# A change to a kernel

A Trainium2 kernel in raw Bass. Each change is traced through the code before it is run; then its result is given, and at the end why.

## The reference

~~~python
import numpy as np
import jax
import jax.numpy as jnp
def _softmax(x, axis=-1):
    return jax.nn.softmax(x, axis=axis)
def _gelu(x):
    return jax.nn.gelu(x, approximate=True)
def _silu(x):
    return jax.nn.silu(x)
def _sigmoid(x):
    return jax.nn.sigmoid(x)
def _layernorm(x, axis=-1, eps=1e-05):
    m = jnp.mean(x, axis=axis, keepdims=True)
    v = jnp.var(x, axis=axis, keepdims=True)
    return (x - m) / jnp.sqrt(v + eps)
def _scatter_add(tgt, idx, src, axis=0):
    return tgt.at[idx].add(src)
def _segment_sum(src, seg, n):
    return jax.ops.segment_sum(src, seg, n)
kernel_name = 'mk_gnn_preln_d1_gnn_r8_57709c'
def setup_inputs(seed: int=0):
    np.random.seed(seed)
    _w = jnp.asarray
    def _rec_inputs():
        import jax
        import jax.numpy as jnp
        _gk = jax.random.key(seed)
        x = -0.0003713 + 1 * jax.random.normal(jax.random.fold_in(_gk, 1), (12500, 128), jnp.float32)
        src = jax.random.randint(jax.random.fold_in(_gk, 2), (200000,), 0, 12500, jnp.int32)
        dst = jax.random.randint(jax.random.fold_in(_gk, 3), (200000,), 0, 12500, jnp.int32)
        _o = jnp.argsort(dst, stable=True)
        src = src[_o]
        dst = dst[_o]
        return (x, src, dst)
    x, src, dst = _rec_inputs()
    def _L0_gnn_setup():
        import jax, jax.numpy as jnp
        import numpy as np
        N, E, D, H = (12500, 75000, 128, 512)
        key = jax.random.key(seed)
        ks = jax.random.split(key, 9)
        s = 0.05
        return {'z': jax.random.normal(ks[0], (N, D), dtype=jnp.float32), 'edge_index': jax.random.randint(ks[1], (2, E), 0, N, dtype=jnp.int64), 'Wg': jax.random.normal(ks[2], (D, D), dtype=jnp.float32) * s, 'Ws': jax.random.normal(ks[3], (D, D), dtype=jnp.float32) * s, 'bg': jnp.zeros((D,), dtype=jnp.float32), 'W1': jax.random.normal(ks[4], (D, H), dtype=jnp.float32) * s, 'b1': jnp.zeros((H,), dtype=jnp.float32), 'W2': jax.random.normal(ks[5], (H, H), dtype=jnp.float32) * s, 'b2': jnp.zeros((H,), dtype=jnp.float32), 'W3': jax.random.normal(ks[6], (H, D), dtype=jnp.float32) * s, 'b3': jnp.zeros((D,), dtype=jnp.float32)}
    _L0_gnn_all = _L0_gnn_setup()
    _L0_gnn_in = {k: v for k, v in _L0_gnn_all.items() if k in ('Wg', 'Ws', 'bg', 'W1', 'b1', 'W2', 'b2', 'W3', 'b3')}
    del _L0_gnn_all
    return {'x': x, 'src': src, 'dst': dst, 'L0_gnn_Wg': _L0_gnn_in['Wg'], 'L0_gnn_Ws': _L0_gnn_in['Ws'], 'L0_gnn_bg': _L0_gnn_in['bg'], 'L0_gnn_W1': _L0_gnn_in['W1'], 'L0_gnn_b1': _L0_gnn_in['b1'], 'L0_gnn_W2': _L0_gnn_in['W2'], 'L0_gnn_b2': _L0_gnn_in['b2'], 'L0_gnn_W3': _L0_gnn_in['W3'], 'L0_gnn_b3': _L0_gnn_in['b3']}
def reference(x, src, dst, L0_gnn_Wg, L0_gnn_Ws, L0_gnn_bg, L0_gnn_W1, L0_gnn_b1, L0_gnn_W2, L0_gnn_b2, L0_gnn_W3, L0_gnn_b3):
    import jax
    import jax.numpy as jnp
    def _L0_gnn_ref(z, edge_index, Wg, Ws, bg, W1, b1, W2, b2, W3, b3):
        import jax, jax.numpy as jnp
        import numpy as np
        N, E, D, H = (12500, 75000, 128, 512)
        src, dst = (edge_index[0], edge_index[1])
        n = z.shape[0]
        msgs = z[src]
        agg = jax.ops.segment_sum(msgs, dst, num_segments=n)
        deg = jax.ops.segment_sum(jnp.ones((src.shape[0],), z.dtype), dst, num_segments=n)
        agg = agg / jnp.maximum(deg, 1.0)[:, None]
        h = jax.nn.relu(agg @ Wg + z @ Ws + bg)
        h = jnp.tanh(h @ W1 + b1)
        h = jnp.tanh(h @ W2 + b2)
        return h @ W3 + b3
    edge_index = jnp.stack([src, dst])
    h = jnp.maximum(_layernorm(x, axis=-1), 0.0)
    x = x + _L0_gnn_ref(h, edge_index, L0_gnn_Wg, L0_gnn_Ws, L0_gnn_bg, L0_gnn_W1, L0_gnn_b1, L0_gnn_W2, L0_gnn_b2, L0_gnn_W3, L0_gnn_b3)
    return x
_drawn_inputs = setup_inputs
def setup_inputs(seed=0):
    import zlib
    import numpy as np
    out = dict(_drawn_inputs(seed))
    spreads = {'L0_gnn_bg': (0.0, 0.1),
     'L0_gnn_b1': (0.0, 0.1),
     'L0_gnn_b2': (0.0, 0.1),
     'L0_gnn_b3': (0.0, 0.1)}
    factors = {}
    for name, (base, spread) in spreads.items():
        noise = np.random.default_rng([zlib.crc32(name.encode()), seed]).standard_normal(out[name].shape)
        drawn = base * np.exp(spread * noise) if base else spread * noise
        out[name] = jnp.asarray(drawn.astype(out[name].dtype))
    for name, factor in factors.items():
        out[name] = (out[name] * factor).astype(out[name].dtype)
    return out
~~~

## The kernel

This version passes the check below. Parts that the changes do not touch are left out, as marked.

~~~python
from contextlib import ExitStack
import numpy as np
import concourse.bass as bass
from concourse import mybir
ALU = mybir.AluOpType
ACT = mybir.ActivationFunctionType
AX = mybir.AxisListType
F32 = mybir.dt.float32
F16 = mybir.dt.float16
I32 = mybir.dt.int32
P = 128
ROWS = 16
DVE_ROWS = 4
GT = 8
RG = 8
RING = RG * GT
RW = 258
RAWG = 8
OWN = 4
BLK = 256
SUB = 128
W = 19
REACH = 21
PB = 32
PERIOD_STEPS = (4, 4, 2, 4, 4, 2, 4, 2, 4, 4, 2, 4, 2, 4, 2, 4, 4)
UT = 36
UCH = 4
CT = UT // UCH
PIECE = 6
# ... lines 30 to 36 stand in the diff
RAW_STEPS = ((0, 1, 2), (1, 2, 3, 4), (3, 4, 5, 6), (5, 6, 7), (7,))
RAW_PAIRS = [(s, g) for s, groups in enumerate(RAW_STEPS) for g in groups]
MIXED_TILES = {3: 4, 4: W}
def at(eng, sem, value):
    if not isinstance(value, int) or value > 0:
        eng.wait_ge(sem, value)
def wait_alone(eng, sem, value, passed):
    eng.wait_ge(sem, value)
    eng.sem_inc(passed)
def gnn_program(nc, x, src, dst, Wg, Ws, bg, W1, b1, W2, b2, W3, b3, out):
    N, D = x.shape
    E = src.shape[0]
    H = W1.shape[1]
    HC = H // P
    NT = BLK // P
    TILES = -(-E // P)
    BLOCKS = -(-N // BLK)
    SUBS = BLOCKS * NT
    UNITS = BLOCKS - PB
    STEPS = PB * NT
    GROUPS = 2 * STEPS + 1
# ... lines 58 to 62 left out
    IC = -(-TILES // P)
# ... lines 64 to 66 left out
    TB = -(-IC // 4)
    PAD_FROM = FULLQ // 32 * 32
    RAWT = RAWG * GT
    OFF = 2 * N
# ... lines 71 to 76 stand in the diff
    UT0 = PB * BLK * E // (N * P) - 20
    UC = IC * P - UT0
# ... lines 79 to 83 left out
    def window_first(s):
        return 16 * s - 16
    def is_unit(m):
        return m >= PB
    PERIODS, ORDER = [], [0, 1, 2]
    for n, count in enumerate(PERIOD_STEPS):
        s0 = PERIODS[-1][0][-1] + 1 if PERIODS else 8
        blocks = [s0 // 2 - 1] + [PB + n - 1] * (n > 0) + [s0 // 2] * (count == 4)
# ... lines 92 to 95 left out
    PLACE = {m: k for k, m in enumerate(ORDER)}
    assert sorted(ORDER) == list(range(BLOCKS))
    with ExitStack() as ctx:
        def sb(name, shape, dt):
            return ctx.enter_context(nc.sbuf_tensor(name, shape, dt))
        def sem(name):
            return ctx.enter_context(nc.semaphore(name))
        table = nc.dram_tensor("h_table", (N, 2 * D), F16, kind="Internal").ap()
# ... lines 104 to 116 left out
        iota = sb("iota", [P, BLK], F32)
# ... lines 118 to 121 left out
        base_tab = sb("base_tab", [P, SUBS], F32)
        first_row = sb("first_row", [1, SUBS], F32)
        iota16 = sb("iota16", [P, P], F16)
# ... lines 125 to 131 stand in the diff
        ring = sb("ring", [P, RING * RW], F16)
        ring_tiles = ring[:].rearrange("p (t w) -> p t w", w=RW)
# ... lines 134 to 137 left out
        idx_all = sb("idx_all", [P, IC * P], I32)
        dst_all = sb("dst_all", [P, IC * P], F32)
# ... lines 140 to 142 left out
        reach_row = dense[0:1, 2 * GT * P:2 * GT * P + SUBS]
# ... lines 144 to 150 stand in the diff
        weight = sb("weight", [P, 2], F32)
# ... lines 152 to 156 left out
        mean_rows = sb("mean_rows", [P, MEAN_BUFS + NT, D], F32)
        group_all = sb("group_all", [P, UC], F16)
# ... lines 159 to 165 stand in the diff
        general = sb("general", [1, 1], I32)
        xin = sb("xin", [P, CHUNKS * ROWS + RR, D], F32)
# ... lines 168 to 189 stand in the diff
        split = [arena[:, k * SPLIT:(k + 1) * SPLIT].bitcast(I32) for k in range(8)]
        A_EARLY = 2 * RAWG * GT * D
# ... lines 192 to 213 left out
        banks = ctx.enter_context(nc.psum_tensor("banks", [P, 8, 512], F32))
# ... lines 215 to 224 left out
        l3_ps = [banks[:, 4 + c % 2, (c // 2) * BLK:(c // 2 + 1) * BLK] for c in range(HC)]
        raw_rel_ps = banks[:, 7, 0:2 * GT].rearrange("p (b t) -> p b t", b=2)
# ... lines 227 to 234 stand in the diff
        qT_ps = banks[:, 7, P:2 * P]
        turn_ps = [banks[:, b, :] for b in (4, 5, 6, 7, 0, 1, 2, 3)]
# ... lines 237 to 250 left out
        iota_ready = sem("iota_ready")
        consts_ready = sem("consts_ready")
        turned = sem("turned")
        idx_turned = sem("idx_turned")
# ... lines 255 to 266 left out
        raw_in = [sem(f"raw_in{s}") for s in range(RAWG)]
# ... lines 268 to 273 left out
        dve_scaled = sem("dve_scaled")
# ... lines 275 to 281 stand in the diff
        raw_rel_held = sem("raw_rel_held")
# ... lines 283 to 285 left out
        base_made = sem("base_made")
        split_done = sem("split_done")
        unit_placed = sem("unit_placed")
        hits_ready = sem("hits_ready")
        group_count_ready = sem("group_count_ready")
# ... lines 291 to 297 stand in the diff
        q_done = sem("q_done")
# ... lines 299 to 304 left out
        wide_ready = sem("wide_ready")
# ... lines 306 to 313 left out
        seg_done = sem("seg_done")
# ... lines 315 to 340 left out
        gen_idx_ready = sem("gen_idx_ready")
# ... lines 342 to 407 left out
        def _(sp):
# ... lines 409 to 486 left out
            with sp.If(repeat):
                again_over_blocks(sp, again)
                sp.wait_ge(out_in, 2 * 16 * NT * BLOCKS)
        @block.gpsimd
        def _(pool):
            nc.gpsimd.memset(ident[:], 0.0).then_inc(ident_zero, 1)
            pool.wait_ge(ident_zero, 1)
            nc.gpsimd.affine_select(out=ident[:], in_=ident[:], compare_op=ALU.not_equal, fill=1.0, base=0,
                                    pattern=[[-1, P]], channel_multiplier=1).then_inc(ident_ready, 1)
            nc.gpsimd.iota(iota[:], pattern=[[1, BLK]], base=0, channel_multiplier=0,
                           allow_small_or_imprecise_dtypes=True).then_inc(iota_ready, 1)
            pool.wait_ge(ident_ready, 1)
            nc.gpsimd.tensor_copy(ident16[:], ident[:]).then_inc(ident_ready, 1)
            nc.gpsimd.iota(threshold[:], pattern=[[0, 1]], base=0, channel_multiplier=SUB,
                           allow_small_or_imprecise_dtypes=True).then_inc(iota_ready, 1)
            nc.gpsimd.iota(base_tab[:], pattern=[[SUB, SUBS]], base=0, channel_multiplier=0,
                           allow_small_or_imprecise_dtypes=True).then_inc(iota_ready, 1)
            nc.gpsimd.iota(first_row[:], pattern=[[16, SUBS]], base=-15, channel_multiplier=0,
                           allow_small_or_imprecise_dtypes=True).then_inc(iota_ready, 1)
            pool.wait_ge(raw_idx_in, 16)
            for g in range(RAWG):
                for j in range(GT):
                    nc.gpsimd.indirect_dma_start(
                        out=raw_rows(g)[:, j, :], out_offset=None, in_=x,
                        in_offset=bass.IndirectOffsetOnAxis(ap=raw_idx[:, g, j:j + 1], axis=0),
# ... lines 512 to 540 stand in the diff
                    over_all_tiles(pool, m, gather_tile)
                    wait_alone(pool, gen_seg, (m + 1) * TILES, issuing)
                    pool.inc_swdge_sem([gen_gathered], [16 * TILES], mode="sub")
        @block.tensor
        def _(pe):
            pe.wait_ge(ident_ready, 1)
            for b in range(2 * TB):
                k, c0 = b // TB, b % TB * 4
                pe.wait_ge(stage_cast, k + 1)
                for c in range(c0, min(c0 + 4, IC)):
                    mm = nc.tensor.transpose(turn_ps[b][:, (c - c0) * P:(c - c0 + 1) * P],
# ... lines 552 to 600 left out
            def turn_own(slot):
                for t in range(NT):
                    for half in range(2):
                        mm = nc.tensor.matmul(own_ps[:, t * P:(t + 1) * P], tblk[:, slot, t, half * D:(half + 1) * D],
                                              ident16[:], start=(half == 0), stop=(half == 1))
                return mm
            def turn_rows(k, slot, use, means, mean_count, buf):
                at(pe, pre_ready, k)
                pe.wait_ge(tblk_in[slot], 16 * NT * use)
                turn_own(slot)
                pe.wait_ge(means, mean_count)
                for t in range(NT):
                    mm = nc.tensor.transpose(mean_ps[:, t * P:(t + 1) * P], mean_rows[:, buf + t, :], ident[:])
                mm.then_inc(pre_turned, 1)
            def turn(k):
                slot, use = slot_use(k)
                turn_rows(k, slot, use, *mean_of(ORDER[k]))
# ... lines 618 to 625 stand in the diff
                pe.wait_ge(oh_rank_ready, UCH * n + c + 1)
                for t in range(CT):
                    mm = nc.tensor.matmul(q_ps, oh_rank[:, c % 2, t],
                                          oh_pay[:, c * CT + t].rearrange("p k g -> p (k g)"),
                                          start=(c == 0 and t == 0), stop=(c == UCH - 1 and t == CT - 1))
                mm.then_inc(q_done, 1)
# ... lines 632 to 686 left out
            def layer3(m, k, beside=None):
                w = width(m)
                for c in range(HC):
                    for q in range(HC):
                        if c == 0 and q % 2 == 0:
                            pe.wait_ge(h2_ready, HC * k + q + 2)
                        if c >= 2 and q == 0:
                            pe.wait_ge(h3_ready, HC * k + c - 1)
                        mm = nc.tensor.matmul(l3_ps[c][:, 0:w], w2[:, q, c * P:(c + 1) * P], h2T[:, q, 0:w],
                                              start=(q == 0), stop=(q == HC - 1))
                        if q == HC - 1:
                            mm.then_inc(l3_done, 1)
                        if beside:
                            beside(HC * c + q)
# ... lines 701 to 751 left out
            def period(n):
# ... lines 753 to 779 left out
                if len(steps) == 4:
# ... lines 781 to 798 left out
                    lead = None
                    def beside_third(slot):
                        nonlocal lead
                        if slot == 3:
                            lead = begin_sums(steps[3])
                        if slot >= 4:
                            sum_tiles(steps[3], lead, some(W, 12, slot - 4))
# ... lines 806 to 814 stand in the diff
                turn_out(kt)
# ... lines 816 to 819 left out
            pe.wait_ge(dst_turned, TB)
# ... lines 821 to 867 left out
        def _(act):
# ... lines 869 to 961 left out
            def take_pairs(n, pairs):
                for pr in pairs:
                    act.wait_ge(pair_done, PAIRS * n + pr + 1)
                    if pr == 0:
                        at(act, sum_done, NP * n)
                    wide_of = min(2, HI - 2 * pr)
# ... lines 968 to 973 stand in the diff
                nc.scalar.copy(q_sb[:, 0:2 * HI], q_ps).then_inc(q_ready, 1)
            def take_codes(n):
                act.wait_ge(qT_done, n + 1)
                at(act, codes_out, 16 * n)
                nc.scalar.copy(qlT[:], qT_ps).then_inc(qlT_ready, 1)
            def period(n):
                _steps, blocks = PERIODS[n]
# ... lines 981 to 986 left out
# ... lines 987 to 992 stand in the diff
                    pr += count
                third = blocks[-1] if len(blocks) == 3 or not n else None
                if n:
                    unit = blocks[1]
# ... lines 997 to 1017 left out
                take_rows(PLACE[PERIODS[n + 1][1][0]])
            first_layers(0, 0)
# ... lines 1020 to 1025 stand in the diff
            take_q(0)
# ... lines 1027 to 1052 left out
        def _(dve):
# ... lines 1054 to 1093 left out
            def norm_low(c):
# ... lines 1095 to 1097 left out
                nc.vector.scalar_tensor_tensor(out=tab[0:p, c * ROWS:c * ROWS + rows, D:2 * D],
                                               in0=hval[0:p, s, 0:rows, 0:D],
                                               scalar=0.0, in1=tab[0:p, c * ROWS:c * ROWS + rows, 0:D],
                                               op0=ALU.max, op1=ALU.subtract).then_inc(pair_ready, 1)
            def take_idx():
                for q in range(TB):
                    n = min(4, IC - 4 * q)
                    dve.wait_ge(turned, q + 1)
                    nc.vector.tensor_copy(idx_by_chunk[:, 4 * q:4 * q + n],
                                          turn_ps[q][:, 0:n * P].rearrange("p (c q) -> p c q", c=n)).then_inc(idx_turned, 1)
# ... lines 1108 to 1116 stand in the diff
            def make_bases():
                dve.wait_ge(iota_ready, 4)
                nc.vector.tensor_copy(iota16[:], iota[:, 0:P])
                nc.vector.tensor_scalar(node16[:], iota[:], 1.0, None, ALU.add)
                nc.vector.tensor_scalar(code_ptr[:, 0:1], threshold[:], 1.0 / SUB, 1.0, ALU.mult, ALU.add
# ... lines 1122 to 1129 stand in the diff
            def take_windows():
                dve.wait_ge(first_spread, 1)
                dve.wait_ge(iota_ready, 4)
                nc.vector.tensor_scalar(mask, first_ps, threshold[:, 0:1], None, ALU.is_lt).then_inc(mask_ready, 1)
                dve.wait_ge(mask_ready, 1)
                nc.vector.tensor_reduce(begun[:], mask, AX.X, ALU.add).then_inc(begun_ready, 1)
            def take_leads():
# ... lines 1137 to 1139 left out
                nc.vector.tensor_scalar(unit_reach[:], begun_ps[:, STEPS:SUBS:NT], float(1 + UT0), 0.0,
                                        ALU.subtract, ALU.max).then_inc(reach_ready, 1)
                dve.wait_ge(reach_ready, 2)
                nc.vector.tensor_scalar(unit_row[:], unit_reach[:], float(UC - UT), None, ALU.min
                                        ).then_inc(lead_ready, 1)
# ... lines 1145 to 1150 stand in the diff
                nc.vector.tensor_scalar(high, sources, 11, 3, ALU.logical_shift_right, ALU.logical_shift_left)
# ... lines 1152 to 1168 left out
            def make_raw_onehot(i):
# ... lines 1170 to 1176 left out
                nc.vector.tensor_tensor(raw_onehot[:, b], iota[:, 0:P].unsqueeze(1).to_broadcast([P, GT, P]),
                                        raw_rel_ps[:, b].unsqueeze(2).to_broadcast([P, GT, P]),
                                        ALU.is_equal).then_inc(raw_onehot_ready, 1)
            def spread_onehot(s, q, n, dsts):
                b = q % 2
                held = (early_rel_ps if s < FIRST + 2 else rel_ps)[:, b, 0:n]
                at(dve, onehot_ready, s - 4)
                nc.vector.tensor_scalar(held, dsts, base_tab[:, s:s + 1], None, ALU.subtract).then_inc(rel_held, 1)
                dve.wait_ge(rel_held, s - 2)
                nc.vector.tensor_tensor(onehot[:, b, 0:n], iota16[:].unsqueeze(1).to_broadcast([P, n, P]),
                                        held.unsqueeze(2).to_broadcast([P, n, P]), ALU.is_equal
                                        ).then_inc(onehot_ready, 1)
# ... lines 1189 to 1197 stand in the diff
                raw_sum, raw_number = sums[:, RAW_AT:RAW_AT + D], sums[:, RAW_AT + D:RAW_AT + D + 1]
                high, low, number = sums[:, 0:D], sums[:, D:2 * D], sums[:, 2 * D:2 * D + 1]
                if s in MIXED_TILES:
                    dve.wait_ge(seg_done, s - 2)
# ... lines 1202 to 1205 left out
                if s in MIXED_TILES:
                    nc.vector.tensor_tensor(counts[:, s:s + 1], number, raw_count[:], ALU.add).then_inc(weight_ready, 1)
# ... lines 1208 to 1229 left out
            def finish(s):
# ... lines 1231 to 1236 left out
                dve.wait_ge(weight_ready, FIRST + s + 1)
# ... lines 1238 to 1241 left out
                dve.wait_ge(high_part_ready, s - 2)
# ... lines 1243 to 1252 stand in the diff
                nc.vector.tensor_scalar(place_ps[:, 2], dst_all[:, bass.ds(lead + UT0, UT)],
                                        base_tab[:, (n + PB) * NT:(n + PB) * NT + 1], 1.0, ALU.subtract, ALU.add
                                        ).then_inc(unit_placed, 1)
                dve.wait_ge(unit_placed, 4 * n + 1)
                nc.vector.tensor_scalar(inside[:], place_ps[:, 2], 1.0, float(BLK), ALU.max, ALU.min
                                        ).then_inc(unit_placed, 1)
# ... lines 1259 to 1303 stand in the diff
                if p < WSLOTS:
                    at(dve, sum_done, NP * (n - 1) + WSLOTS + p + 1)
                elif p < NP + WSLOTS:
                    dve.wait_ge(pair_done, PAIRS * n + -(-PIECES[p - WSLOTS][1] // 2))
                else:
                    dve.wait_ge(sum_done, NP * n + p - WSLOTS - NP + 1)
            def match_codes(n, pieces):
                for p in pieces:
                    lo, hi = PIECES[p]
                    if p == 0:
                        dve.wait_ge(codes_in, 16 * (n + 1))
                    take_wide(n, p)
                    for j in range(2):
                        ins = nc.vector.tensor_scalar(wide_l[:, p % WSLOTS, 0:hi - lo, j, :],
                                                      codes[:, lo * P:hi * P].rearrange("p (g w) -> p g w", w=P),
                                                      code_ptr[:, j:j + 1], None, ALU.is_equal)
                    ins.then_inc(wide_ready, 1)
            def match_nodes(n, pieces):
                for p in pieces:
                    lo, hi = PIECES[p]
                    take_wide(n, NP + p)
                    for g in range(lo, hi):
                        ins = nc.vector.tensor_scalar(wide[:, (NP + p) % WSLOTS, g - lo], node16[:], qd[:, g:g + 1], None,
                                                      ALU.is_equal)
                    ins.then_inc(wide_ready, 1)
# ... lines 1329 to 1360 left out
            def residual(k):
                slot, use = slot_use(k)
                dve.wait_ge(xblk_in[slot], 16 * NT * use)
                add_residual(k, slot)
            def add_residual(k, slot):
                dve.wait_ge(l4_done, k + 1)
# ... lines 1367 to 1375 stand in the diff
            def period(n):
                steps, blocks = PERIODS[n]
                last = n == UNITS - 1
                k = PLACE[blocks[0]]
                if not last:
                    place_edges(n + 1)
# ... lines 1382 to 1419 stand in the diff
                norm_stats(c + 1)
# ... lines 1421 to 1460 left out
            raw_finish(4)
# ... lines 1462 to 1476 stand in the diff
            residual(1)
# ... lines 1478 to 1485 left out
            dve.wait_ge(unit_mean_done, NT * UNITS)
            dve.wait_ge(mean_done, STEPS)
            nc.vector.tensor_reduce(total[:], counts[:], AX.X, ALU.add).then_inc(total_ready, 1)
            residual(LAST_UNIT)
            dve.wait_ge(verdict_turned, 1)
            nc.vector.tensor_scalar(general[:], verdict_ps, float(E), None, ALU.not_equal).then_inc(general_ready, 1)
# ... lines 1492 to 1498 stand in the diff
                    wait_alone(dve, gen_seg, n, dve_passed)
                def general_block(m, k):
# ... lines 1501 to 1506 left out
                    dve.wait_ge(gen_xblk_in, 16 * NT * (m + 1))
# ... lines 1508 to 1524 left out
~~~

## The check

Each version is built for the chip and then run in the instruction-level simulator with its race detector on. The run must end, and the outputs must be finite and agree with the reference within bounds. A version can fail by a data race, a semaphore race, a deadlock, NaN or inf, wrong values, a read of memory that it has not written, or a refusal by the build. The simulator fills memory that was never written with NaN and refuses most reads of bytes that still belong to an earlier tile.

## Change 1, to the kernel above

~~~diff
--- before.py
+++ after.py
@@ -30,7 +30,7 @@
 WIDEST = 7
 WSLOTS = 4
 PAIRS_BETWEEN = (1, 1, 2, 1, 1, 2, 1, 2, 1, 1, 2, 1, 1, 2, 1, 2)
-ARENA = 29268
+ARENA = 29638
 RAW_AT = 264
 SCALE = 1024.0
 EPS = 1e-5
@@ -71,6 +71,7 @@
     FIRST = len(RAW_STEPS)
     MEAN_BUFS = 4
     HI = 8 * CHUNKS + 1
+    HG = HI + HI % 2
     PAIRS = -(-HI // 2)
     PIECES = [(a, a + PIECE if a + WIDEST < HI else HI) for a in range(0, HI - 1, PIECE)]
     NP = len(PIECES)
@@ -125,7 +126,6 @@
         node16 = sb("node16", [P, BLK], F16)
         code_ptr = sb("code_ptr", [P, 2], F32)
         before16 = sb("before16", [P, P], F16)
-        upto16 = sb("upto16", [P, P], F16)
         eps = sb("eps", [P, 1], F32)
         primed = sb("primed", [P, 1], F32)
         dense = sb("dense", [P, (2 * HC + 3) * BLK + NT * D], F32)
@@ -144,7 +144,7 @@
         lead_row = sb("lead_row", [1, SUBS], I32)
         unit_reach = sb("unit_reach", [1, UNITS], F32)
         unit_row = sb("unit_row", [1, UNITS], I32)
-        idx_slot = sb("idx_slot", [P, RG // 2, 2 * GT], I32)
+        general_idx = sb("general_idx", [P, 1], I32)
         counts = sb("counts", [P, SUBS], F32)
         total = sb("total", [P, 1], F32)
         raw_count = sb("raw_count", [P, 1], F32)
@@ -159,7 +159,9 @@
         code_all = sb("code_all", [P, UC], F16)
         inside = sb("inside", [P, UT], F32)
         outside = sb("outside", [P, UT], F32)
-        group_count = sb("group_count", [P, HI + 1], F16)
+        earlier_sum = outside
+        group16 = sb("group16", [P, 2 * UT], F16)
+        carry16 = sb("carry16", [P, HG], F16)
         q_sb = sb("q_sb", [P, P], F32)
         qd = sb("qd", [P, HI], F32)
         qlT = sb("qlT", [P, P], F16)
@@ -168,22 +170,24 @@
         tab = xin[:].bitcast(F16)
         arena = sb("arena", [P, ARENA], F16)
         A_LB = HI * RW
-        GW = UT + 1
-        A_SCAN = A_LB + HI * GW
-        A_PAY = A_SCAN + HI * GW
+        A_COUNT = A_LB + UT * HG
+        A_EARLIER = A_COUNT + UT // 2 * HG
+        A_PAY = A_EARLIER + UT * UT
         A_OHR = A_PAY + 2 * UT * HI
         A_W = A_OHR + 2 * CT * P
         unit_msgs = arena[:, 0:A_LB].rearrange("p (g w) -> p g w", w=RW)
         codes = arena[:, A_LB:A_LB + HI * P]
-        hits_row = arena[:, A_LB:A_SCAN]
-        hits = hits_row.rearrange("p (g t) -> p g t", t=GW)
-        places_row = arena[:, A_SCAN:A_PAY]
-        places = places_row.rearrange("p (g t) -> p g t", t=GW)
+        hits = arena[:, A_LB:A_COUNT].rearrange("p (t g) -> p t g", g=HG)
+        group_count = arena[:, A_COUNT:A_EARLIER].rearrange("p (t g) -> p t g", g=HG)
+        earlier = arena[:, A_EARLIER:A_PAY].rearrange("p (d t) -> p d t", t=UT)
         oh_pay = arena[:, A_PAY:A_OHR].rearrange("p (t k g) -> p t k g", k=2, g=HI)
+        group_of = group16[:, UT:2 * UT]
+        group_before = bass.AP(tensor=group_of.tensor, offset=0, ap=[group_of.ap[0], [1, UT], [1, UT]])
         oh_rank = arena[:, A_OHR:A_W].rearrange("p (b t w) -> p b t w", b=2, t=CT)
         wide = arena[:, A_W:A_W + WSLOTS * WIDEST * BLK].rearrange("p (s g d) -> p s g d", s=WSLOTS, d=BLK)
         wide_l = arena[:, A_W:A_W + WSLOTS * WIDEST * BLK].rearrange("p (s g j w) -> p s g j w", s=WSLOTS, g=WIDEST, j=2)
-        assert HI * P <= A_OHR - A_LB and HI * GW <= 3 * PIECE * P and 2 * HI * GW <= 5 * PIECE * P
+        assert HI * P <= A_OHR - A_LB and A_EARLIER - A_LB <= 4 * PIECE * P and A_PAY - A_LB <= 6 * PIECE * P
+        assert HG % 2 == 0 and UT % 4 == 0 and HI <= HG
         raw = arena[:, 0:2 * RAWG * GT * D].bitcast(F32).rearrange("p (g j d) -> p g j d", g=RAWG, j=GT)
         hval = arena[:, A_OHR:A_OHR + 4 * ROWS * (D + 2)].bitcast(F32).rearrange("p (s r d) -> p s r d", s=2, r=ROWS)
         SPLIT = 2 * UC
@@ -227,8 +231,8 @@
         unit_ps = [banks[:, 6 + b, :] for b in range(2)]
         place_ps = banks[:, 1, 0:3 * UT].rearrange("p (k t) -> p k t", k=3)
         rank_ps = banks[:, 1, 3 * UT:4 * UT]
-        zero_ps = banks[:, 1, 4 * UT:4 * UT + 1]
-        rel_ps = banks[:, 1, 5 * UT:5 * UT + 2 * W].rearrange("p (b j) -> p b j", b=2)
+        iota_ps = banks[:, 1, 6 * UT + 2 * W:6 * UT + 2 * W + HG]
+        rel_ps = banks[:, 1, 6 * UT:6 * UT + 2 * W].rearrange("p (b j) -> p b j", b=2)
         early_rel_ps = banks[:, 7, 2 * GT:2 * GT + 2 * W].rearrange("p (b j) -> p b j", b=2)
         carry_ps = banks[:, 2, 512 - HI:512]
         q_ps = banks[:, 7, 0:2 * HI]
@@ -275,7 +279,6 @@
         high_ready = sem("high_ready")
         pair_ready = sem("pair_ready")
         table_in = [sem(f"table_in{s}") for s in range(2)]
-        idx_ready = sem("idx_ready")
         issuing = sem("issuing")
         dve_passed = sem("dve_passed")
         gathered = [sem(f"gathered{s}") for s in range(RG)]
@@ -291,7 +294,8 @@
         carry_done = sem("carry_done")
         carry_taken = sem("carry_taken")
         oh_pay_ready = sem("oh_pay_ready")
-        scanned = sem("scanned")
+        halves_counted = sem("halves_counted")
+        earlier_ready = sem("earlier_ready")
         picked_ready = sem("picked_ready")
         rank_ready = sem("rank_ready")
         oh_rank_ready = sem("oh_rank_ready")
@@ -512,29 +516,26 @@
                     ).then_inc(raw_in[g], 16)
             table_whole(pool)
             pool.wait_ge(turned, 2 * TB)
-            def gather_group(g, k):
+            pool.wait_ge(idx_turned, TB)
+            def gather_group(g):
                 for j in range(GT):
                     nc.gpsimd.indirect_dma_start(
-                        out=ring_tiles[:, k * GT + j, 0:2 * D], out_offset=None, in_=table,
-                        in_offset=bass.IndirectOffsetOnAxis(ap=idx_slot[:, k // 2, k % 2 * GT + j:k % 2 * GT + j + 1], axis=0),
-                    ).then_inc(gathered[k], 16)
-            def gather_pair(pair, k):
-                wait_alone(pool, idx_ready, pair - RAWG // 2 + 1, issuing)
-                gather_group(2 * pair, k)
-                gather_group(2 * pair + 1, k + 1)
-            with pool.Fori(1, GROUPS // RG) as i:
-                for k in range(0, RG, 2):
-                    gather_pair(i * (RG // 2) + k // 2, k)
-            for pair in range(GROUPS // RG * (RG // 2), GROUPS // 2):
-                gather_pair(pair, 2 * pair % RG)
-            wait_alone(pool, idx_ready, GROUPS // 2 - RAWG // 2 + 1, issuing)
-            gather_group(GROUPS - 1, (GROUPS - 1) % RG)
+                        out=ring_tiles[:, g % RG * GT + j, 0:2 * D], out_offset=None, in_=table,
+                        in_offset=bass.IndirectOffsetOnAxis(ap=idx_all[:, g * GT + j:g * GT + j + 1], axis=0),
+                    ).then_inc(gathered[g % RG], 16)
+            for pair in range(RAWG // 2, GROUPS // 2):
+                if pair >= RAWG:
+                    wait_alone(pool, seg_done, pair - 5, issuing)
+                gather_group(2 * pair)
+                gather_group(2 * pair + 1)
+            wait_alone(pool, seg_done, GROUPS // 2 - 5, issuing)
+            gather_group(GROUPS - 1)
             with pool.If(is_general(pool)):
                 def gather_tile(t, n):
                     wait_alone(pool, gen_idx_ready, n, issuing)
                     nc.gpsimd.indirect_dma_start(
                         out=ring_tiles[:, 0, 0:2 * D], out_offset=None, in_=table,
-                        in_offset=bass.IndirectOffsetOnAxis(ap=idx_slot[:, 0, 0:1], axis=0),
+                        in_offset=bass.IndirectOffsetOnAxis(ap=general_idx[:, 0:1], axis=0),
                     ).then_inc(gen_gathered, 16)
                 with pool.Fori(0, BLOCKS) as m:
                     pool.sem_inc(gen_counting)
@@ -618,8 +619,9 @@
             def carry_groups(n):
                 pe.wait_ge(group_count_ready, n + 1)
                 pe.wait_ge(oblk_ready, PLACE[PERIODS[n - 1][1][0]] if n else 1)
-                nc.tensor.matmul(carry_ps, before16[:], group_count[:, 1:HI + 1], start=True, stop=False)
-                nc.tensor.matmul(carry_ps, upto16[:], group_count[:, 0:HI], start=False, stop=True).then_inc(carry_done, 1)
+                for t in range(UT // 4):
+                    mm = nc.tensor.matmul(carry_ps, before16[:], group_count[:, t, 0:HI], start=(t == 0), stop=(t == UT // 4 - 1))
+                mm.then_inc(carry_done, 1)
             def place_chunk(n, c):
                 if c == 0:
                     at(pe, pair_taken, PAIRS * n)
@@ -806,9 +808,11 @@
                     layer3(third, kt, beside_third)
                 else:
                     kt = k + 1
-                    layer3(unit, kt)
-                    place_chunk(n + 1, 0)
-                    place_chunk(n + 1, 1)
+                    def beside_short(slot):
+                        if slot == 9:
+                            place_chunk(n + 1, 0)
+                            place_chunk(n + 1, 1)
+                    layer3(unit, kt, beside_short)
                 layer4(kt)
                 place_chunk(n + 1, 2)
                 place_chunk(n + 1, 3)
@@ -968,6 +972,10 @@
                     nc.scalar.copy(unit_msgs[:, 2 * pr:2 * pr + wide_of, 0:2 * D],
                                    unit_ps[pr % 2][:, 0:wide_of * 2 * D].rearrange("p (g d) -> p g d", d=2 * D)
                                    ).then_inc(pair_taken, 1)
+            def take_carry(n):
+                act.wait_ge(carry_done, n + 1)
+                at(act, picked_ready, 2 * n)
+                nc.scalar.copy(carry16[:, 0:HI], carry_ps).then_inc(carry_taken, 1)
             def take_q(n):
                 act.wait_ge(q_done, UCH * (n + 1))
                 at(act, qd_held, n)
@@ -987,6 +995,8 @@
                 for slot, count in enumerate(PAIRS_BETWEEN):
                     if slot % HC == HC - 1:
                         after_layer3(first, k, [slot // HC])
+                    if slot == 9 and n < UNITS - 1:
+                        take_carry(n + 1)
                     if slot == HC * HC - 1 and n:
                         take_rows(k + 1)
                     take_pairs(n, range(pr, pr + count))
@@ -1020,6 +1030,7 @@
             after_layer3(0, 0)
             take_out(0)
             first_layers(1, 1)
+            take_carry(0)
             after_layer3(1, 1)
             take_out(1)
             take_rows(2)
@@ -1108,9 +1119,6 @@
                 dve.wait_ge(idx_turned, TB)
                 dve.wait_ge(raw_idx_in, 16)
                 nc.vector.tensor_copy(idx_all[:, 0:RAWT], raw_idx.rearrange("p g j -> p (g j)"))
-                for pair in range(RAWG // 2, RAWG):
-                    nc.vector.tensor_copy(idx_slot[:, pair % (RG // 2)], idx_all[:, pair * 2 * GT:(pair + 1) * 2 * GT]
-                                          ).then_inc(idx_ready, 1)
             def count_ring():
                 dve.wait_ge(turned, 2 * TB)
                 nc.vector.memset(ring_tiles[:, :, 2 * D:2 * D + 1], 1.0)
@@ -1122,8 +1130,8 @@
                                         ).then_inc(base_made, 1)
                 dve.wait_ge(base_made, 1)
                 nc.vector.tensor_scalar(code_ptr[:, 1:2], code_ptr[:, 0:1], float(P), None, ALU.add)
-                nc.vector.memset(group_count[:, 0:1], 0.0)
-                nc.vector.tensor_scalar(upto16[:], node16[:, 0:P], code_ptr[:, 0:1], -1.0, ALU.is_ge, ALU.mult)
+                nc.vector.memset(group16[:, 0:UT], -1.0)
+                nc.vector.memset(carry16[:], 0.0)
                 nc.vector.tensor_scalar(before16[:], node16[:, 0:P], code_ptr[:, 0:1], None, ALU.is_gt
                                         ).then_inc(base_made, 1)
                 dve.wait_ge(base_made, 2)
@@ -1145,6 +1153,8 @@
                 nc.vector.tensor_scalar(lead_row[:], reach_row, 0.0, float(REACH), ALU.max, ALU.min
                                         ).then_inc(lead_ready, 1)
                 dve.wait_ge(lead_ready, 2)
+                read_lead(FIRST)
+                read_unit_lead(0)
             def split_sources():
                 sources = idx_all[:, UT0:UT0 + UC]
                 high, row, late, half, tenth, odd, part, code = split
@@ -1189,9 +1199,15 @@
             def make_mixed_onehot(s):
                 n = MIXED_TILES[s]
                 spread_onehot(s, s % 4, n, dst_all[:, RAWT:RAWT + n])
+            leads, unit_leads = {}, {}
+            def read_lead(s):
+                leads[s] = dve.value_load(lead_row[0:1, s:s + 1], min_val=0, max_val=REACH)
+            def read_unit_lead(n):
+                unit_leads[n] = dve.value_load(unit_row[0:1, n:n + 1], min_val=0, max_val=UC - UT)
             def make_onehot(s):
-                lead = dve.value_load(lead_row[0:1, s:s + 1], min_val=0, max_val=REACH)
-                spread_onehot(s, s % 4, W, dst_all[:, bass.ds(lead + window_first(s), W)])
+                spread_onehot(s, s % 4, W, dst_all[:, bass.ds(leads[s] + window_first(s), W)])
+                if s + 1 < STEPS:
+                    read_lead(s + 1)
             def raw_finish(s):
                 b = s % 2
                 sums = seg_ps[b]
@@ -1243,10 +1259,8 @@
                 dve.wait_ge(pre_turned, PLACE[(s - MEAN_BUFS) // NT] + 1)
                 nc.vector.scalar_tensor_tensor(out=mean_rows[:, s % MEAN_BUFS], in0=low, scalar=sub_share[:, b:b + 1],
                                                in1=high_part[:, b], op0=ALU.mult, op1=ALU.add).then_inc(mean_done, 1)
-            def fill_idx(pair, slot):
-                nc.vector.tensor_copy(idx_slot[:, slot], idx_all[:, bass.ds(pair * 2 * GT, 2 * GT)]).then_inc(idx_ready, 1)
             def place_edges(n):
-                lead = dve.value_load(unit_row[0:1, n:n + 1], min_val=0, max_val=UC - UT)
+                lead = unit_leads[n]
                 at(dve, wide_ready, 2 * NP * (n - 1) + WSLOTS)
                 at(dve, oh_rank_ready, UCH * n)
                 nc.vector.tensor_copy(place_ps[:, 1], code_all[:, bass.ds(lead, UT)])
@@ -1259,45 +1273,60 @@
                 dve.wait_ge(unit_placed, 4 * n + 2)
                 nc.vector.tensor_tensor(outside[:], place_ps[:, 2], inside[:], ALU.subtract).then_inc(unit_placed, 1)
                 dve.wait_ge(unit_placed, 4 * n + 3)
-                nc.vector.scalar_tensor_tensor(out=place_ps[:, 0], in0=outside[:], scalar=512.0,
+                nc.vector.scalar_tensor_tensor(out=group_of, in0=outside[:], scalar=512.0,
                                                in1=group_all[:, bass.ds(lead, UT)], op0=ALU.mult, op1=ALU.add
                                                ).then_inc(unit_placed, 1)
                 dve.wait_ge(unit_placed, 4 * n + 4)
-                nc.vector.tensor_tensor(hits[:, :, 1:GW], iota16[:, 0:HI].unsqueeze(2).to_broadcast([P, HI, UT]),
-                                        place_ps[:, 0].unsqueeze(1).to_broadcast([P, HI, UT]), ALU.is_equal
-                                        ).then_inc(hits_ready, 1)
+                nc.vector.tensor_tensor(hits, iota_ps.unsqueeze(1).to_broadcast([P, UT, HG]),
+                                        group_of.unsqueeze(2).to_broadcast([P, UT, HG]), ALU.is_equal).then_inc(hits_ready, 1)
+                if n + 1 < UNITS:
+                    read_unit_lead(n + 1)
                 dve.wait_ge(hits_ready, n + 1)
             def count_groups(n):
+                half, quarter = UT // 2, UT // 4
                 at(dve, carry_done, n)
-                with nc.allow_low_precision(reason="counts of at most UT edges are exact in float16"):
-                    nc.vector.tensor_reduce(group_count[:, 1:HI + 1], hits[:, :, 1:GW], AX.X, ALU.add
-                                            ).then_inc(group_count_ready, 1)
+                nc.vector.tensor_tensor(group_count, hits[:, 0:half], hits[:, half:UT], ALU.add).then_inc(halves_counted, 1)
+                dve.wait_ge(halves_counted, n + 1)
+                nc.vector.tensor_tensor(group_count[:, 0:quarter], group_count[:, 0:quarter], group_count[:, quarter:half], ALU.add
+                                        ).then_inc(group_count_ready, 1)
+            def count_earlier(n):
+                half, quarter = UT // 2, UT // 4
+                at(dve, wide_ready, 2 * NP * (n - 1) + WSLOTS + 2)
+                nc.vector.tensor_tensor(earlier, group_of.unsqueeze(1).to_broadcast([P, UT, UT]), group_before, ALU.is_equal
+                                        ).then_inc(earlier_ready, 1)
+                dve.wait_ge(earlier_ready, 4 * n + 1)
+                nc.vector.tensor_tensor(earlier[:, 0:half], earlier[:, 0:half], earlier[:, half:UT], ALU.add
+                                        ).then_inc(earlier_ready, 1)
+                dve.wait_ge(earlier_ready, 4 * n + 2)
+                nc.vector.tensor_tensor(earlier[:, 0:quarter], earlier[:, 0:quarter], earlier[:, quarter:half], ALU.add
+                                        ).then_inc(earlier_ready, 1)
+                dve.wait_ge(earlier_ready, 4 * n + 3)
+                nc.vector.tensor_reduce(earlier_sum[:], earlier[:, 0:quarter].rearrange("p d t -> p t d"), AX.X, ALU.add
+                                        ).then_inc(earlier_ready, 1)
             def load_edges(n):
                 at(dve, wide_ready, 2 * NP * (n - 1) + NP)
                 for k in range(2):
-                    ins = nc.vector.tensor_tensor(oh_pay[:, :, k].rearrange("p t g -> p g t"), hits[:, :, 1:GW],
-                                                  place_ps[:, 1 + k].unsqueeze(1).to_broadcast([P, HI, UT]), ALU.mult)
+                    ins = nc.vector.tensor_tensor(oh_pay[:, :, k], hits[:, :, 0:HI],
+                                                  place_ps[:, 1 + k].unsqueeze(2).to_broadcast([P, UT, HI]), ALU.mult)
                 ins.then_inc(oh_pay_ready, 1)
-            def take_carry(n):
-                dve.wait_ge(carry_done, n + 1)
-                nc.vector.tensor_copy(hits[:, :, 0:1], carry_ps.unsqueeze(2)).then_inc(carry_taken, 1)
-            def scan_places(n):
+                dve.wait_ge(oh_pay_ready, n + 1)
+            def rank_edges(n):
                 dve.wait_ge(carry_taken, n + 1)
-                at(dve, wide_ready, 2 * NP * (n - 1) + NP)
-                nc.vector.tensor_tensor_scan(places_row, zero_ps.to_broadcast([P, HI * GW]), hits_row, 0.0, ALU.add, ALU.add
-                                             ).then_inc(scanned, 1)
-            def rank_edges(n):
-                dve.wait_ge(scanned, n + 1)
-                nc.vector.tensor_tensor(places[:, :, 1:GW], places[:, :, 1:GW], hits[:, :, 1:GW], ALU.mult
+                nc.vector.tensor_tensor(hits, hits, carry16[:].unsqueeze(1).to_broadcast([P, UT, HG]), ALU.mult
                                         ).then_inc(picked_ready, 1)
-                dve.wait_ge(picked_ready, n + 1)
-                nc.vector.tensor_reduce(rank_ps, places[:, :, 1:GW].rearrange("p g t -> p t g"), AX.X, ALU.add
-                                        ).then_inc(rank_ready, 1)
-                dve.wait_ge(rank_ready, n + 1)
+                dve.wait_ge(picked_ready, 2 * n + 1)
+                nc.vector.tensor_tensor(hits[:, :, 0:HG // 2], hits[:, :, 0:HG // 2], hits[:, :, HG // 2:HG], ALU.add
+                                        ).then_inc(picked_ready, 1)
+                dve.wait_ge(picked_ready, 2 * n + 2)
+                nc.vector.tensor_reduce(rank_ps, hits[:, :, 0:HG // 2], AX.X, ALU.add).then_inc(rank_ready, 1)
+                dve.wait_ge(rank_ready, 2 * n + 1)
+                dve.wait_ge(earlier_ready, 4 * n + 4)
+                nc.vector.tensor_tensor(rank_ps, rank_ps, earlier_sum[:], ALU.add).then_inc(rank_ready, 1)
+                dve.wait_ge(rank_ready, 2 * n + 2)
             def spread_ranks(n, chunks):
                 for c in chunks:
                     at(dve, q_done, UCH * n + max(c - 1, 0))
-                    nc.vector.tensor_tensor(oh_rank[:, c % 2], node16[:, 0:P].unsqueeze(1).to_broadcast([P, CT, P]),
+                    nc.vector.tensor_tensor(oh_rank[:, c % 2], iota16[:].unsqueeze(1).to_broadcast([P, CT, P]),
                                             rank_ps[:, c * CT:(c + 1) * CT].unsqueeze(2).to_broadcast([P, CT, P]),
                                             ALU.is_equal).then_inc(oh_rank_ready, 1)
             def take_wide(n, p):
@@ -1367,9 +1396,6 @@
                 at(dve, out_in, 16 * NT * k)
                 nc.vector.tensor_tensor(oblk[:], out_ps, xblk[:, slot], ALU.add).then_inc(oblk_ready, 1)
             def step(s):
-                dve.wait_ge(seg_done, s - 2)
-                if 2 * (s + 3) < GROUPS:
-                    fill_idx(s + 3, (s + 3) % 4)
                 finish(s)
                 if s + 2 < STEPS:
                     make_onehot(s + 2)
@@ -1382,38 +1408,46 @@
                 match_codes(n, [4])
                 if not last:
                     count_groups(n + 1)
-                match_codes(n, [5, 6])
+                match_codes(n, [5])
+                if not last:
+                    count_earlier(n + 1)
+                match_codes(n, [6])
                 step(steps[0])
                 match_codes(n, [7])
-                if not last:
-                    take_carry(n + 1)
-                    load_edges(n + 1)
-                    scan_places(n + 1)
-                match_nodes(n, [0, 1])
-                residual(k)
-                step(steps[1])
-                match_nodes(n, [2, 3])
                 if last:
+                    match_nodes(n, [0, 1])
+                    residual(k)
+                    step(steps[1])
+                    match_nodes(n, [2, 3])
                     residual(k + 1)
                     step(steps[2])
                     match_nodes(n, [4, 5, 6, 7])
                     finish_unit(n)
                     residual(k + 2)
                     return
+                load_edges(n + 1)
                 rank_edges(n + 1)
                 spread_ranks(n + 1, range(2))
+                residual(k)
+                step(steps[1])
+                match_nodes(n, [0, 1])
                 if len(steps) == 4:
+                    match_nodes(n, [2, 3])
                     if n:
                         residual(k + 1)
                     step(steps[2])
-                spread_ranks(n + 1, range(2, UCH))
-                if len(steps) == 4:
+                    spread_ranks(n + 1, range(2, UCH))
                     step(steps[3])
-                residual(PLACE[blocks[-1]])
+                    residual(PLACE[blocks[-1]])
+                else:
+                    spread_ranks(n + 1, range(2, UCH))
+                    residual(PLACE[blocks[-1]])
+                    match_nodes(n, [2, 3])
                 match_nodes(n, [4, 5, 6, 7])
                 take_nodes(n + 1)
+                match_codes(n + 1, range(WSLOTS - 1))
                 finish_unit(n)
-                match_codes(n + 1, range(WSLOTS))
+                match_codes(n + 1, [WSLOTS - 1])
             norm_stats(0)
             norm_shift(0)
             for c in range(TC):
@@ -1462,15 +1496,14 @@
             make_onehot(6)
             split_sources()
             nc.vector.memset(unit_msgs[:, :, 2 * D:2 * D + 1], 1.0).then_inc(base_made, 1)
-            nc.vector.memset(zero_ps, 0.0).then_inc(base_made, 1)
+            nc.vector.tensor_copy(iota_ps, iota[:, 0:HG]).then_inc(base_made, 1)
             dve.wait_ge(base_made, 4)
             step(5)
             residual(0)
             place_edges(0)
             count_groups(0)
+            count_earlier(0)
             load_edges(0)
-            take_carry(0)
-            scan_places(0)
             rank_edges(0)
             spread_ranks(0, range(2))
             step(6)
@@ -1492,7 +1525,7 @@
             residual(LAST_POOL)
             with dve.If(is_general(dve)):
                 def spread_tile(t, n):
-                    nc.vector.tensor_copy(idx_slot[:, 0, 0:1], idx_all[:, bass.ds(t, 1)]).then_inc(gen_idx_ready, 1)
+                    nc.vector.tensor_copy(general_idx[:, 0:1], idx_all[:, bass.ds(t, 1)]).then_inc(gen_idx_ready, 1)
                     nc.vector.tensor_scalar(onehot[:, 0, 0:NT, :].rearrange("p t w -> p (t w)"), iota[:],
                                             dst_all[:, bass.ds(t, 1)], None, ALU.is_equal
                                             ).then_inc(gen_onehot, 1)
~~~

### Trace

1. Hunks in order.
- Constants: `ARENA` becomes 29638, and `HG = HI + HI % 2` is new.
- Tensors: `upto16`, `idx_slot` and the old `group_count` go. `general_idx`, `group16`, `carry16` and the alias `earlier_sum = outside` come.
- Arena: `hits` becomes tile-major; `group_count` and `earlier` live in the arena; `places` goes.
- PSUM bank 1: `zero_ps` goes, `iota_ps` comes, `rel_ps` moves.
- Semaphores: `idx_ready` and `scanned` go; `halves_counted` and `earlier_ready` come.
- Pool: gathers are unrolled, read `idx_all`, and wait on `seg_done`.
- PE: the carry is nine matmuls; in short periods `place_chunk` 0 and 1 move inside layer 3.
- ACT: takes the carry.
- DVE: leads are read ahead, ranks computed anew, `step` loses its `seg_done` wait, `period` is reordered.

2. Sizes. N=12500 gives BLOCKS 49, UNITS 17, STEPS 64, GROUPS 129. `CHUNKS` is not printed; the old `ARENA` fixes it. With HI=49: 49·258=12642, +2·49·37=16268, +3528=19796, +2304=22100, +7168=29268, the old constant. So HI=49, HG=50, PAIRS=25, NP=8.
New: A_COUNT 14442, A_EARLIER 15342, A_PAY 16638, A_OHR 20166, A_W 22470, end 29638. This equals `ARENA`. Asserts: 6272≤7524, 2700≤3072, 3996≤4608. `hval` ends at 28486. SBUF growth per partition is 740+248 bytes against 612 removed, which is small.

3. Bank 1 columns: `place_ps` 0–107, `rank_ps` 108–143, `rel_ps` 216–253, `iota_ps` 254–303. These are disjoint and inside 512. The remaining bank map is left out. `iota_ps` is written by `tensor_copy(iota_ps, iota[:, 0:HG])`, then `base_made` 4 is waited before `place_edges(0)`.

4. Are the operands legal? `hits` compares `iota_ps` (PSUM) with `group_of` (SBUF); `load_edges` takes `hits` (SBUF) and `place_ps`; the last rank add takes `rank_ps` and `earlier_sum` (SBUF). Each has one PSUM tensor input, the limit the Trainium skill's PSUM page gives for VectorE. PSUM outputs are fp32. The two new reduces write fp32 tensors, so dropping the low-precision permission leaves no fp16 reduce.

5. `group_before`: element (d,t) is `group16[d+t]`, index 0 to 70 of 72. `group_of[t]` is index 36+t, so d names tile t−36+d, always earlier. Indices 0–35 hold −1.0, which no in-window group 0–48 equals. Summing over d gives the earlier equal tiles of the same partition. The halves 36→18→9 and a reduce of 9 cover all d.

6. Rank. `before16[p,q]` is q+1 > p+1, so the matmul counts strictly earlier partitions. Hits 36→18→9 are summed by nine matmuls, `start` at t=0 and `stop` at t=8. Rank is carry plus earlier, counted from 0, and `spread_ranks` now compares with `iota16`, also from 0. The old inclusive scan was matched against `node16`, from 1. Consistent. Column 49 of `carry16` is zero from the memset.

7. fp16 in `group_of`: is anything lost? In-window values are 0–48, exact. An outside edge has magnitude at least 512−48 and cannot round into 0–48. A far pad may overflow to infinity; its value for pads is not printed. It is used only in equality tests, so it yields no hit, and an `earlier` count among pads meets a zero payload. No NaN arises from it.

8. Overwriting `codes` (starts at A_LB, 768 per piece). For unit n+1, `place_edges` waits `wide_ready` 16n+4: pieces 0–3 read, 3072 ≥ 2700, covering hits and group_count. `count_earlier` waits 16n+6: 4608 ≥ 3996. `load_edges` waits 16n+8, all. Each follows the matching `match_codes` call, so no wait is on a later own instruction. The next codes depend on q, which depends on rank, hence on all reads of these regions.

9. Same-engine hazards. `halves_counted` n+1 precedes the in-place quarter add; `earlier_ready` 4n+1, 4n+2, 4n+3 separate the reductions, and 4n+4 precedes the use of `earlier_sum`. `oh_pay_ready` n+1 precedes the overwriting of `hits`; `picked_ready` 2n+1 and 2n+2 and `rank_ready` 2n+1 and 2n+2 close the rest. `outside` is read at `unit_placed` 4n+4 before it is reused.

10. Pool. Pair p has tiles 16p to 16p+15. Step s reads from 16s−16 up to 16s−16+21+18, so pair p−4 is last read by step p−3. `seg_done` counts steps from 3, so it must be p−5. The wait is `pair - 5`: pair 8 waits 3 (steps 3–5), pair 63 waits 58, the last group 59 (step 61). Pairs 4–7 fill the four first ring slots. Group 8 starts at column 64, the first past `idx_all[:, 0:RAWT]`, and `idx_turned` TB orders those bytes. `general_idx` is written before `gen_idx_ready`.

11. `step` loses `dve.wait_ge(seg_done, s - 2)`. Does `finish` still wait before reading its sums? The top of `finish` is left out; what remains printed waits `weight_ready` only, which DVE itself raises. If the missing lines hold no such wait, this is a race. It cannot be settled here.

12. Leads. `lead_ready` 2 is waited, then `read_lead(FIRST)` and `read_unit_lead(0)`; `make_onehot(s)` loads s+1 and `place_edges` loads n+1. Each key exists before its use, provided calls run in order, as the shown `make_onehot(s + 2)` does.

13. ACT carry. `take_carry(n)` waits `carry_done` n+1 and `picked_ready` 2n, so the preceding reads of `carry16` are over. The memset precedes the `base_made` increment and, through `group_count_ready`, the carry. Bank 2: PE's carry waits for `oblk_ready`, and the later output work for that block needs ACT beyond this copy.

14. Cycles. In period n ACT reaches slot 9 with 15 pairs taken. `count_groups(n+1)` needs `match_codes` piece 4, whose slot needs 3 pairs, so DVE gets there. Where PE issues `carry_groups` is left out; a place beyond slot 9 plus what ACT must still give would deadlock, likewise in the prologue between `first_layers(1, 1)` and `after_layer3(1, 1)`. In the short period `match_nodes` [2,3] comes after the last residual; a cycle would need PE to want those pieces before `turn_out(kt)`, also left out. `place_chunk` at slot 9 uses bank 7 while layer 3 uses banks 4 and 5; its ranks come from `spread_ranks(n + 1, range(2))`, ahead of `residual(k)`.

15. Weighing. Nothing printed fails: sizes, ranks, slot counts and hazards close. Left open are the wait in `finish` (a race if absent) and PE's placing of the carry and node sums (a deadlock if late). The riskiest new access is the pool's gather into a reused ring slot, closed by `wait_alone(pool, seg_done, pair - 5, issuing)`. The forecast is a pass.

Verdict before the run: it passes the check (chance of passing: 70 in 100).

### Result

The version produced NaN or inf.

~~~text
NonfiniteError: group16 has 54400 nonfinite elements, 23.61111111111111%
~~~

## Trying a fix

The message says that 54400 elements of `group16`, 23.61 percent, are nonfinite. That is 17/72 of 230400, or 128·36·50: the broadcast read of `group_of` by `hits`, with 8.5 of 36 tiles bad. E=200000 fills 1562.5 tiles, so the last unit's window, tiles 1535 to 1570, holds exactly 8.5 tiles of pads. The changed line `out=group_of, in0=outside[:], scalar=512.0` stores in float16 what previously went to fp32 `place_ps[:, 0]`. Any distance of 128 or more overflows to infinity. Step 7 foresaw this and judged it harmless. A repair must keep outside codes finite yet apart from 0 to 48. A smaller scale cannot serve such distances; a 0/1 flag in `outside` can, without another instruction.

~~~diff
--- before.py
+++ after.py
@@ -1272,5 +1272,5 @@
                                         ).then_inc(unit_placed, 1)
                 dve.wait_ge(unit_placed, 4 * n + 2)
-                nc.vector.tensor_tensor(outside[:], place_ps[:, 2], inside[:], ALU.subtract).then_inc(unit_placed, 1)
+                nc.vector.tensor_tensor(outside[:], place_ps[:, 2], inside[:], ALU.not_equal).then_inc(unit_placed, 1)
                 dve.wait_ge(unit_placed, 4 * n + 3)
                 nc.vector.scalar_tensor_tensor(out=group_of, in0=outside[:], scalar=512.0,
~~~

`inside` equals the place exactly for nodes 1 to 256, so their groups stay unchanged; all others gain 512, which float16 holds exactly for small groups. Equal codes among outside edges change only ranks whose payload is zero. Operands, sizes and semaphore counts stay as they were. The fault arose in the last unit, so most of the schedule had already run. What remains is the left-out wait in `finish`, the tail, and whether `not_equal` between tensors is accepted. Chance of passing: 87 in 100.

The patched version passed the check.

The run confirms that a finite code for outside edges meets the check; the patched version was not run on a chip. The patch removes the infinity that the message reports and gives up only the distance; by the code the outputs do not depend on that infinity, so for the output it only quiets the check. "Any distance of 128 or more overflows" is too wide: 128 below the block, groups 17 to 48 stay finite; from 129 all overflow. "A smaller scale cannot serve such distances" is unproven: a scale of 49 keeps outside codes apart from 0 to 48 and finite at distances up to 1300, and the padding value is unprinted.

## Why change 1 failed

The deciding rule, no inf on the way, comes from the message: an operand must be finite even where it only feeds equality tests. The fp32 `place_ps[:, 0]` protected these lines before, since it held the same product for padding too. By the code the inf gives no hit and a finite `earlier` count with zero payload. A chip would therefore likely get the same output (not run); the checker objects.

The trace in hindsight. Step 7 went wrong. It wrote "A far pad may overflow to infinity" and went on with "It is used only in equality tests, so it yields no hit". The reasoning about hits holds, but it assumed that only outputs must be finite. The step had the failure in hand and judged it by its effect on the result.

That padding enters the last window could have been counted: `TILES` is 1563, block 48 starts near tile 1536, and `UT` = 36 reaches past the last edge. Padding must lie outside the block, and `OFF = 2 * N` is a printed hint that it lies far outside.

Step 15 then left open only a race and a deadlock and did not carry the infinity forward, so its "Nothing printed fails" was false. The patched version leaves the open points, in `finish` and in PE's placing of the carry, as they were and met the check, so they do not fail there. Step 11 also misread a detail: the printed part of `finish` waits on `high_part_ready` and `pre_turned` as well as `weight_ready`.

To carry over. When a change moves a scaled intermediate from fp32 to float16, take its range over padding as well as real data against 65504. An inf that only feeds comparisons still fails a checker that tests operands for finiteness.
